# A change to a kernel

A Trainium2 kernel in raw Bass. Each change is traced through the code before it is run; then its result is given, and at the end why.

## The inputs

The reference program's inputs, by name, type and shape:

~~~text
r_dense_features: float32 [512, 128]
ids: int32 [512, 26]
tbl_0: float32 [1250, 128]
tbl_1: float32 [1000, 128]
tbl_2: float32 [1250, 128]
tbl_3: float32 [125000, 128]
tbl_4: float32 [12500, 128]
tbl_5: float32 [1000, 128]
tbl_6: float32 [12500, 128]
tbl_7: float32 [12500, 128]
tbl_8: float32 [1250, 128]
tbl_9: float32 [1250, 128]
tbl_10: float32 [1250, 128]
tbl_11: float32 [1000, 128]
tbl_12: float32 [12500, 128]
tbl_13: float32 [1250, 128]
tbl_14: float32 [12500, 128]
tbl_15: float32 [1250, 128]
tbl_16: float32 [1000, 128]
tbl_17: float32 [1000, 128]
tbl_18: float32 [1250, 128]
tbl_19: float32 [12500, 128]
tbl_20: float32 [12500, 128]
tbl_21: float32 [12500, 128]
tbl_22: float32 [1000, 128]
tbl_23: float32 [1250, 128]
tbl_24: float32 [1000, 128]
tbl_25: float32 [1000, 128]
W_top1: float32 [607, 512]
b_top1: float32 [512]
W_top2: float32 [512, 256]
b_top2: float32 [256]
W_top3: float32 [256, 1]
~~~

## The kernel

This version passes the check below. Lines that stand in the diff are not repeated here, as marked.

~~~python
from contextlib import ExitStack
import concourse.bass as bass
from concourse import mybir
F32 = mybir.dt.float32
BF16 = mybir.dt.bfloat16
F16 = mybir.dt.float16
I32 = mybir.dt.int32
I16 = mybir.dt.int16
ALU = mybir.AluOpType
ACT = mybir.ActivationFunctionType
P = 128
Q = 32
NQ = P // Q
HALF = Q // 2
FIELDS = 26
N = FIELDS + 1
FOLD = N // 2
# ... lines 18 to 34 stand in the diff
    return s >= 1 and s <= r < s + FOLD
def pair_row(r, s):
    if s == 0 and r <= FOLD:
        return None
    c = s - 1 if laid_over(r, s) else FOLD + s
    lo, hi = min(r, c), max(r, c)
    return None if lo == hi else lo * N - lo * (lo + 1) // 2 + hi - lo - 1
def dlrm(nc, dense, ids, ids_by_field, tables, chunked, w1, pair_weights, over_rows, b1, w2, b2, w3, out):
    batch = dense.shape[0]
    tiles = batch // P
    n1, n2 = w1.shape[1], w2.shape[1]
# ... lines 46 to 55 stand in the diff
            return ctx.enter_context(nc.sbuf_tensor(name, shape, dt))
        def bank(name):
            return ctx.enter_context(nc.psum_tensor(name, [P, 512], F32))
        def sem(name):
            return ctx.enter_context(nc.semaphore(name))
        ids_sb = sb("ids_sb", [P, tiles, FIELDS], I32)
        dense_sb = sb("dense_sb", [P, tiles, P])
        rows = sb("rows", [P, tiles, len(GATHERED), P])
# ... lines 64 to 79 stand in the diff
        w_again = sb("w_again", [P, n1])
        w2_sb = sb("w2_sb", [P, u1, n2])
        w3_sb = sb("w3_sb", [P, u2])
        b1_sb = sb("b1_sb", [P, u1])
        b2_sb = sb("b2_sb", [P, u2])
        ident = sb("ident", [P, P])
        ident16 = sb("ident16", [P, P], F16)
        turned = [bank(f"turned{i}") for i in range(2)]
# ... lines 88 to 97 stand in the diff
        gathered = {f: sem(f"gathered{f}") for f in GATHERED}
        weights_summed = sem("weights_summed")
        ident_cleared = sem("ident_cleared")
        ident_made = sem("ident_made")
# ... lines 102 to 108 stand in the diff
        onehot_made = sem("onehot_made")
        rows_picked = sem("rows_picked")
        picked_placed = sem("picked_placed")
        transposed = sem("transposed")
        placed = [sem(f"placed_from_bank{b}") for b in range(2)]
        gram_done = sem("gram_done")
        laid_under = sem("laid_under")
        laid_over_all = sem("laid_over_all")
        layer1_done = sem("layer1_done")
        relu1 = [sem("relu1_by_scalar"), sem("relu1_by_vector")]
        layer2_done = sem("layer2_done")
        relu2 = sem("relu2")
        layer3_done = sem("layer3_done")
        y_kept = sem("y_kept")
# ... lines 123 to 135 stand in the diff
        def _(sp):
# ... lines 137 to 152 stand in the diff
                         ).then_inc(weights_loaded, 16)
            sp.dma_start(b2_sb[:, :], b2.rearrange("(u p) -> p u", p=P), allow_slow_non_contiguous=True
                         ).then_inc(weights_loaded, 16)
            sp.dma_start(w3_sb[:, :], w3.rearrange("(u p) o -> p (u o)", p=P), allow_slow_non_contiguous=True
                         ).then_inc(weights_loaded, 16)
            sp.dma_start(w2_sb[:, :, :], w2.rearrange("(u p) n -> p u n", p=P)).then_inc(weights_loaded, 16)
            sp.wait_ge(y_kept, tiles)
            sp.dma_start(out.rearrange("s o -> o s"), y_sb[:, :, :].rearrange("o p t -> o (p t)")).then_inc(stored, 16)
            sp.wait_ge(stored, 16)
        @block.gpsimd
        def _(pool):
            pool.memset(ident[:, :], 0.0).then_inc(ident_cleared, 1)
# ... lines 165 to 176 stand in the diff
                        out=rows[:, t, n, :], out_offset=None, in_=tables[f],
# ... lines 178 to 193 stand in the diff
            dve.tensor_copy(ident16[:, :], ident[:, :]).then_inc(ident16_made, 1)
            dve.wait_ge(row_int_made, 1)
# ... lines 196 to 388 stand in the diff
                    last = pe.matmul(top[0][0:1, P:2 * P], w3_sb[:, v:v + 1], h2[:, v, :],
                                     start=(v == 0), stop=(v == u2 - 1))
                last.then_inc(layer3_done, 1)
# ... lines 392 to 449 stand in the diff
    import concourse.bacc as _bacc
    from concourse.bass_utils import run_bass_kernel_spmd as _run
    nc = _bacc.Bacc("TRN2", target_bir_lowering=False, num_devices=1)
    arrays, args = {}, {}
    for name in inputs:
        if name in [f"tbl_{f}" for f in FOUND]:
            continue
        a = _np.ascontiguousarray(inputs[name])
        arrays[f"in_{name}_dram"] = a
        args[name] = nc.dram_tensor(f"in_{name}_dram", a.shape, mybir.dt.from_np(a.dtype),
                                    kind="ExternalInput").ap()
    batch = inputs["r_dense_features"].shape[0]
    w1 = inputs["W_top1"]
    pair_weights = _np.zeros((P, RUN, w1.shape[1]), w1.dtype)
    over_rows = _np.zeros((P, RUN), _np.int32)
    for s in range(SLOTS):
        g, j = s // RUN, s % RUN
        for row in range(N):
            over_rows[Q * g + row, j] = laid_over(row, s)
# ... lines 469 to 488 stand in the diff
~~~

## The check

Each version is built for the chip and then run in the instruction-level simulator with its race detector on. The run must end, and the outputs must be finite and agree with the reference within bounds. A version can fail by a data race, a semaphore race, a deadlock, NaN or inf, wrong values, a read of memory that it has not written, or a refusal by the build. The simulator fills memory that was never written with NaN and refuses most reads of bytes that still belong to an earlier tile.

## Change 1, to the kernel above

~~~diff
--- before.py
+++ after.py
@@ -18,17 +18,16 @@
 SLOTS = N - FOLD
 RUN = -(-SLOTS // NQ)
 FOUND = [1, 5, 11, 16, 17, 22, 24, 25]
-LATE = 23
-CHUNKS = [8] * len(FOUND) + [10]
-GROUPS = [(7, 4), (3, 3), (0, 2), (21, 2), (13, 4), (19, 2), (11, 1), (24, 1)]
-GATHERED = [v - 1 for first, many in GROUPS for v in range(first, first + many) if v]
+CHUNKS = 8
+PIECES = 4
+GROUPS = [(7, 8, 9, 10), (3, 4, 5), (0, 1), (19, 20, 21, 22), (13, 14, 15, 16), (11, 24)]
+GATHERED = [v - 1 for group in GROUPS for v in group if v]
 assert sorted(FOUND + GATHERED) == list(range(FIELDS))
-WARM_UP = 24
-AFTER_PICK = {1: [(0, 0), (0, 1)], 2: [(0, 2), (0, 3)], 3: [(0, 4), (0, 5)], 4: [(0, 6), (0, 7)], 5: [(1, 0)],
-              6: [(1, 1), (1, 2)], 7: [(1, 3), (1, 4)]}
-def groups_before(t, n, b=None):
-    each = [len(GROUPS)] + [len(GROUPS) - 1] * (t - 1) if t else []
-    return sum(len([i for i in range(many) if b is None or i % 2 == b]) for many in each + [n])
+WARM_UP = (13, 10)
+def turn(t, n):
+    return t * len(GROUPS) + n
+def sample(h, q, m):
+    return h * P // 2 + q * HALF + m
 def quadrant_slots(g):
     return min(RUN, SLOTS - RUN * g)
 def laid_over(r, s):
@@ -46,10 +45,8 @@
     u1, u2 = n1 // P, n2 // P
     half = u1 // 2
     npair = N * (N - 1) // 2
-    found = FOUND + [LATE]
-    first_tile = [0] * len(FOUND) + [1]
-    width = [batch - P * t for t in first_tile]
-    made_rows = max(n * w for n, w in zip(CHUNKS, width))
+    words = CHUNKS * P
+    piece = words // PIECES
     ctx = ExitStack()
     with ctx:
         def sb(name, shape, dt=F32):
@@ -64,16 +61,17 @@
         vecs = sb("vecs", [P, tiles, P, N])
         dense_t = sb("dense_t", [P, tiles, P])
         pair_dots = sb("pair_dots", [P, 2, RUN, P])
-        h1 = sb("h1", [P, u1, P])
+        h1 = sb("h1", [P, 2, u1, P])
         h2 = sb("h2", [P, u2, P])
         y_sb = sb("y_sb", [1, P, tiles])
-        row_int = sb("row_int", [P, max(CHUNKS)], I32)
-        row = sb("row", [P, max(CHUNKS)])
-        table = [sb(f"table{m}", [P, chunks * P]) for m, chunks in enumerate(CHUNKS)]
-        rest = sb("rest", [P, 2, max(CHUNKS) * P])
-        low = sb("low", [P, 2, max(CHUNKS) * P], BF16)
-        wanted = sb("wanted", [P, len(found), batch], I16)
-        onehot = sb("onehot", [P, 2, made_rows], BF16)
+        row_int = sb("row_int", [P, CHUNKS], I32)
+        row = sb("row", [P, CHUNKS])
+        table = [sb(f"table{m}", [P, words]) for m in range(len(FOUND))]
+        rest = sb("rest", [P, 2, words])
+        low = sb("low", [P, 2, words], BF16)
+        ids16 = sb("ids16", [P, tiles, 1], F16)
+        wanted = sb("wanted", [P, len(FOUND), batch], I16)
+        onehot = sb("onehot", [P, 2, CHUNKS * batch], BF16)
         w_pair = sb("w_pair", [P, RUN, n1])
         over = sb("over", [P, RUN], I32)
         w_dense = sb("w_dense", [P, n1])
@@ -88,10 +86,11 @@
         gram = [bank(f"gram{i}") for i in range(2)]
         acc = [bank(f"acc{i}") for i in range(2)]
         top = [bank(f"top{i}") for i in range(2)]
-        picked = top
+        sent_ids, picked = acc[0], top
         ids_loaded = sem("ids_loaded")
         dense_loaded = sem("dense_loaded")
-        table_loaded = [sem(f"table_loaded{m}") for m in range(len(CHUNKS))]
+        pieces_loaded = [sem(f"piece{i}_loaded") for i in range(PIECES)]
+        table_loaded = [sem(f"table_loaded{m}") for m in range(len(FOUND))]
         w1_dense_loaded = sem("w1_dense_loaded")
         weights_loaded = sem("weights_loaded")
         over_loaded = sem("over_loaded")
@@ -102,7 +101,10 @@
         ident16_made = sem("ident16_made")
         row_int_made = sem("row_int_made")
         row_made = sem("row_made")
-        wanted_loaded = [sem("first_wanted_loaded"), sem("wanted_loaded")]
+        ids16_made = sem("ids16_made")
+        ids_sent = sem("ids_sent")
+        first_wanted_made = sem("first_wanted_made")
+        wanted_loaded = sem("wanted_loaded")
         grams_cleared = sem("grams_cleared")
         rest_made = sem("rest_made")
         low_made = sem("low_made")
@@ -123,13 +125,15 @@
         stored = sem("stored")
         WEIGHTS = 4 + RUN
         block = ctx.enter_context(nc.Block())
-        def chunks_before(m):
-            return sum(CHUNKS[:m])
-        def halves(m):
-            middle = CHUNKS[m] // 2
-            return [(0, middle), (middle, CHUNKS[m])]
+        def half_words(i):
+            return slice(i * words // 2, (i + 1) * words // 2)
+        def wait_table(eng, m, c):
+            if m:
+                eng.wait_ge(table_loaded[m], 16)
+            else:
+                eng.wait_ge(pieces_loaded[c * PIECES // CHUNKS], 16)
         def chunk_rows(m, c):
-            return onehot[:, m % 2, c * width[m]:(c + 1) * width[m]]
+            return onehot[:, m % 2, c * batch:(c + 1) * batch]
         def upper_half(words):
             return words.bitcast(BF16).rearrange("p (n h) -> p n h", h=2)[:, :, 1]
         @block.sync
@@ -137,16 +141,18 @@
             def load_table(m):
                 sp.dma_start(table[m][:, :], chunked[m]).then_inc(table_loaded[m], 16)
             sp.dma_start(ids_sb[:, :, :], ids.rearrange("(p t) f -> p t f", t=tiles)).then_inc(ids_loaded, 16)
-            sp.dma_start(wanted[:, 0:1, :], ids_by_field[0:1, :].partition_broadcast(P)).then_inc(wanted_loaded[0], 16)
-            load_table(0)
-            sp.dma_start(wanted[:, 1:, :], ids_by_field[1:, :].partition_broadcast(P)).then_inc(wanted_loaded[1], 16)
+            for i in range(PIECES):
+                sp.dma_start(table[0][:, i * piece:(i + 1) * piece], chunked[0][:, i * piece:(i + 1) * piece]
+                             ).then_inc(pieces_loaded[i], 16)
+            sp.dma_start(wanted[:, 1:, :], ids_by_field[1:, :].partition_broadcast(P)).then_inc(wanted_loaded, 16)
             load_table(1)
             sp.dma_start(dense_sb[:, :, :], dense.rearrange("(p t) d -> p t d", t=tiles)).then_inc(dense_loaded, 16)
+            load_table(2)
             sp.dma_start(over[:, :], over_rows).then_inc(over_loaded, 16)
-            for m in range(2, len(found)):
+            for m in range(3, len(FOUND)):
                 load_table(m)
-                if m < 2 + RUN:
-                    sp.dma_start(w_pair[:, m - 2, :], pair_weights[:, m - 2, :]).then_inc(weights_loaded, 16)
+            for j in range(RUN):
+                sp.dma_start(w_pair[:, j, :], pair_weights[:, j, :]).then_inc(weights_loaded, 16)
             sp.dma_start(w_dense[:, :], w1[0:P, :]).then_inc(w1_dense_loaded, 16)
             sp.dma_start(w_again[:, :], w1[P + npair:P + npair + P, :]).then_inc(w1_dense_loaded, 16)
             sp.dma_start(b1_sb[:, :], b1.rearrange("(u p) -> p u", p=P), allow_slow_non_contiguous=True
@@ -165,12 +171,10 @@
             pool.wait_ge(ident_cleared, 1)
             pool.affine_select(out=ident[:, :], in_=ident[:, :], compare_op=ALU.not_equal, fill=1.0, base=0,
                                pattern=[[-1, P]], channel_multiplier=1).then_inc(ident_made, 1)
-            pool.iota(row_int[:, :], pattern=[[P, max(CHUNKS)]], base=0, channel_multiplier=1).then_inc(row_int_made, 1)
+            pool.iota(row_int[:, :], pattern=[[P, CHUNKS]], base=0, channel_multiplier=1).then_inc(row_int_made, 1)
             pool.wait_ge(ids_loaded, 16)
             for t in range(tiles):
                 for n, f in enumerate(GATHERED):
-                    if t and f == LATE:
-                        continue
                     if t:
                         pool.wait_ge(gathered[f], 16 * t)
                     pool.indirect_dma_start(
@@ -178,16 +182,18 @@
                         in_offset=bass.IndirectOffsetOnAxis(ap=ids_sb[:, t, f:f + 1], axis=0),
                     ).then_inc(gathered[f], 16)
         def place(eng, copy, t, n):
-            first, many = GROUPS[n]
-            eng.wait_ge(transposed, groups_before(t, n) + 1)
-            src = turned[n % 2][:, 0:many * P].rearrange("d (n p) -> d n p", n=many)
-            if first == 0:
+            vs = GROUPS[n]
+            i = turn(t, n)
+            eng.wait_ge(transposed, i + 1)
+            src = turned[i % 2][:, 0:len(vs) * P].rearrange("d (n p) -> d n p", n=len(vs))
+            if vs[0] == 0:
                 copy(dense_t[:, t, :], src[:, 0, :])
-            copy(vecs[:, t, :, first:first + many].rearrange("d p n -> d n p"), src).then_inc(placed[n % 2], 1)
+            copy(vecs[:, t, :, vs[0]:vs[-1] + 1:vs[1] - vs[0]].rearrange("d p n -> d n p"), src).then_inc(placed[i % 2], 1)
         def gram_cells(h, q, first, many):
             return gram[h][Q * q:Q * q + Q, 0:HALF * N].rearrange("k (p c) -> k c p", c=N)[:, first:first + many, :]
         def dot_cells(t, h, q, g, first, many):
-            return pair_dots[Q * g:Q * g + Q, t % 2, first:first + many, Q * q + HALF * h:Q * q + HALF * h + HALF]
+            p = sample(h, q, 0)
+            return pair_dots[Q * g:Q * g + Q, t % 2, first:first + many, p:p + HALF]
         @block.vector
         def _(dve):
             dve.wait_ge(ident_made, 1)
@@ -196,193 +202,392 @@
             dve.tensor_copy(row[:, :], row_int[:, :]).then_inc(row_made, 1)
             for h in range(2):
                 dve.memset(gram[h][:, 0:HALF * N], 0.0).then_inc(grams_cleared, 1)
-            dve.wait_ge(row_made, 1)
-            for m in range(len(found)):
-                if m >= 2:
-                    dve.wait_ge(rows_picked, m - 1)
-                dve.wait_ge(wanted_loaded[min(m, 1)], 16)
-                for c in range(CHUNKS[m]):
-                    dve.tensor_scalar(chunk_rows(m, c), wanted[:, m, P * first_tile[m]:], row[:, c:c + 1], None,
-                                      ALU.is_equal).then_inc(onehot_made, 1)
-                dve.wait_ge(table_loaded[m], 16)
-                for lo, hi in halves(m):
-                    words = slice(lo * P, hi * P)
-                    dve.tensor_tensor(rest[:, m % 2, words], table[m][:, words], upper_half(table[m][:, words]),
-                                      ALU.subtract).then_inc(rest_made, 1)
-                for n, (lo, hi) in enumerate(halves(m)):
-                    words = slice(lo * P, hi * P)
-                    dve.wait_ge(rest_made, 2 * m + n + 1)
-                    dve.tensor_tensor(low[:, m % 2, words], rest[:, m % 2, words],
-                                      upper_half(rest[:, m % 2, words]), ALU.subtract).then_inc(low_made, 1)
-            dve.wait_ge(w1_dense_loaded, 32)
-            dve.tensor_tensor(w_dense[:, :], w_dense[:, :], w_again[:, :], ALU.add).then_inc(weights_summed, 1)
-            dve.wait_ge(weights_loaded, WEIGHTS * 16)
-            def lay_over(t):
-                for h in range(2):
-                    for q in range(NQ):
-                        dve.wait_ge(laid_under, (t * 2 + h) * NQ + q + 1)
-                        for g in range(NQ):
-                            j, w = int(g == 0), quadrant_slots(g)
-                            rows_over = over[Q * g:Q * g + Q, j:w].rearrange("k (j o) -> k j o", o=1)
-                            last = dve.copy_predicated(dot_cells(t, h, q, g, j, w - j),
-                                                       rows_over.to_broadcast([Q, w - j, HALF]),
-                                                       gram_cells(h, q, RUN * g + j - 1, w - j))
+            dve.wait_ge(ids_loaded, 16)
+            dve.tensor_copy(ids16[:, :, 0], ids_sb[:, :, FOUND[0]]).then_inc(ids16_made, 1)
+            def compare(m, c):
+                if c == 0:
+                    dve.wait_ge(row_made, 1)
+                    if m == 0:
+                        dve.wait_ge(first_wanted_made, 1)
+                    else:
+                        dve.wait_ge(wanted_loaded, 16)
+                    if m >= 2:
+                        dve.wait_ge(rows_picked, m - 1)
+                dve.tensor_scalar(chunk_rows(m, c), wanted[:, m, :], row[:, c:c + 1], None,
+                                  ALU.is_equal).then_inc(onehot_made, 1)
+            def take_rest(m, i):
+                wait_table(dve, m, i * CHUNKS // 2)
+                wait_table(dve, m, (i + 1) * CHUNKS // 2 - 1)
+                dve.tensor_tensor(rest[:, m % 2, half_words(i)], table[m][:, half_words(i)],
+                                  upper_half(table[m][:, half_words(i)]), ALU.subtract).then_inc(rest_made, 1)
+            def take_low(m, i):
+                dve.wait_ge(rest_made, 2 * m + i + 1)
+                dve.tensor_tensor(low[:, m % 2, half_words(i)], rest[:, m % 2, half_words(i)],
+                                  upper_half(rest[:, m % 2, half_words(i)]), ALU.subtract).then_inc(low_made, 1)
+            def sum_weights():
+                dve.wait_ge(w1_dense_loaded, 32)
+                dve.tensor_tensor(w_dense[:, :], w_dense[:, :], w_again[:, :], ALU.add).then_inc(weights_summed, 1)
+            def lay_over(t, h, q):
+                if t == 0:
+                    dve.wait_ge(over_loaded, 16)
+                dve.wait_ge(laid_under, (t * 2 + h) * NQ + q + 1)
+                for g in range(NQ):
+                    j, w = int(g == 0), quadrant_slots(g)
+                    rows_over = over[Q * g:Q * g + Q, j:w].rearrange("k (j o) -> k j o", o=1)
+                    last = dve.copy_predicated(dot_cells(t, h, q, g, j, w - j),
+                                               rows_over.to_broadcast([Q, w - j, HALF]),
+                                               gram_cells(h, q, RUN * g + j - 1, w - j))
+                if q == NQ - 1:
                     last.then_inc(laid_over_all, 1)
             def first_layer(t):
+                if t == 0:
+                    dve.wait_ge(weights_loaded, WEIGHTS * 16)
+                if t >= 2:
+                    dve.wait_ge(layer2_done, u2 * (t - 1))
                 dve.wait_ge(layer1_done, t * 2 + 2)
                 for u in range(half, u1):
-                    last = dve.tensor_scalar(h1[:, u, :], acc[u // half][:, u % half * P:(u % half + 1) * P],
+                    last = dve.tensor_scalar(h1[:, t % 2, u, :], acc[1][:, (u - half) * P:(u - half + 1) * P],
                                              b1_sb[:, u:u + 1], 0.0, ALU.add, ALU.max)
                 last.then_inc(relu1[1], 1)
             def keep(t):
                 dve.wait_ge(layer3_done, t + 1)
                 dve.tensor_copy(y_sb[0:1, :, t], top[0][0:1, P:2 * P]).then_inc(y_kept, 1)
-            dve.wait_ge(over_loaded, 16)
-            lay_over(0)
-            place(dve, dve.tensor_copy, 1, 6)
+            take_rest(0, 0)
+            take_rest(0, 1)
+            take_low(0, 0)
+            take_low(0, 1)
+            take_rest(1, 0)
+            take_rest(1, 1)
+            take_low(1, 0)
+            compare(0, 0)
+            compare(0, 1)
+            compare(0, 2)
+            compare(0, 3)
+            compare(0, 4)
+            compare(0, 5)
+            compare(0, 6)
+            compare(0, 7)
+            compare(1, 0)
+            compare(1, 1)
+            compare(1, 2)
+            compare(1, 3)
+            compare(1, 4)
+            compare(1, 5)
+            compare(1, 6)
+            compare(1, 7)
+            take_low(1, 1)
+            compare(2, 0)
+            compare(2, 1)
+            compare(2, 2)
+            compare(2, 3)
+            compare(2, 4)
+            take_rest(2, 0)
+            compare(2, 5)
+            compare(2, 6)
+            take_rest(2, 1)
+            compare(2, 7)
+            take_low(2, 0)
+            take_low(2, 1)
+            sum_weights()
+            compare(3, 0)
+            compare(3, 1)
+            compare(3, 2)
+            compare(3, 3)
+            compare(3, 4)
+            take_rest(3, 0)
+            compare(3, 5)
+            compare(3, 6)
+            take_rest(3, 1)
+            compare(3, 7)
+            take_low(3, 0)
+            take_low(3, 1)
+            compare(4, 0)
+            compare(4, 1)
+            compare(4, 2)
+            compare(4, 3)
+            compare(4, 4)
+            take_rest(4, 0)
+            compare(4, 5)
+            compare(4, 6)
+            take_rest(4, 1)
+            compare(4, 7)
+            take_low(4, 0)
+            take_low(4, 1)
+            compare(5, 0)
+            compare(5, 1)
+            compare(5, 2)
+            compare(5, 3)
+            compare(5, 4)
+            take_rest(5, 0)
+            compare(5, 5)
+            compare(5, 6)
+            take_rest(5, 1)
+            compare(5, 7)
+            take_low(5, 0)
+            take_low(5, 1)
+            compare(6, 0)
+            compare(6, 1)
+            compare(6, 2)
+            compare(6, 3)
+            compare(6, 4)
+            take_rest(6, 0)
+            compare(6, 5)
+            compare(6, 6)
+            take_rest(6, 1)
+            compare(6, 7)
+            take_low(6, 0)
+            take_low(6, 1)
+            compare(7, 0)
+            compare(7, 1)
+            compare(7, 2)
+            compare(7, 3)
+            compare(7, 4)
+            take_rest(7, 0)
+            compare(7, 5)
+            compare(7, 6)
+            take_rest(7, 1)
+            compare(7, 7)
+            take_low(7, 0)
+            take_low(7, 1)
+            lay_over(0, 0, 0)
+            lay_over(0, 0, 1)
+            lay_over(0, 0, 2)
+            lay_over(0, 0, 3)
+            lay_over(0, 1, 0)
+            lay_over(0, 1, 1)
             place(dve, dve.tensor_copy, 2, 0)
-            lay_over(1)
+            lay_over(0, 1, 2)
+            lay_over(1, 0, 0)
+            lay_over(0, 1, 3)
             place(dve, dve.tensor_copy, 2, 2)
+            lay_over(1, 0, 1)
+            lay_over(1, 0, 2)
+            lay_over(1, 0, 3)
+            lay_over(1, 1, 0)
+            lay_over(1, 1, 1)
+            lay_over(1, 1, 2)
             first_layer(0)
+            lay_over(1, 1, 3)
             place(dve, dve.tensor_copy, 2, 4)
-            place(dve, dve.tensor_copy, 2, 6)
+            first_layer(1)
+            lay_over(2, 0, 0)
+            lay_over(2, 0, 1)
+            place(dve, dve.tensor_copy, 3, 0)
+            lay_over(2, 0, 2)
+            lay_over(2, 1, 0)
+            lay_over(2, 0, 3)
+            place(dve, dve.tensor_copy, 3, 2)
+            lay_over(2, 1, 1)
+            lay_over(2, 1, 2)
+            lay_over(2, 1, 3)
             keep(0)
-            lay_over(2)
-            first_layer(1)
-            place(dve, dve.tensor_copy, 3, 0)
+            first_layer(2)
+            place(dve, dve.tensor_copy, 3, 4)
             keep(1)
-            first_layer(2)
-            place(dve, dve.tensor_copy, 3, 2)
-            place(dve, dve.tensor_copy, 3, 4)
-            place(dve, dve.tensor_copy, 3, 6)
+            lay_over(3, 0, 0)
+            lay_over(3, 0, 1)
+            lay_over(3, 0, 2)
+            lay_over(3, 0, 3)
+            lay_over(3, 1, 0)
+            lay_over(3, 1, 1)
+            lay_over(3, 1, 2)
+            lay_over(3, 1, 3)
             keep(2)
-            lay_over(3)
             first_layer(3)
             keep(3)
         @block.scalar
         def _(act):
             def copy(dst, src):
                 return act.activation(dst, src, ACT.Copy)
+            act.wait_ge(ids_sent, 1)
+            copy(wanted[:, 0, :], sent_ids[:, :]).then_inc(first_wanted_made, 1)
             def place_picked(m):
                 act.wait_ge(rows_picked, m + 1)
-                v = found[m] + 1
-                copy(vecs[:, first_tile[m]:, :, v].rearrange("d t p -> d (t p)"),
-                     picked[m % 2][:, 0:width[m]]).then_inc(picked_placed, 1)
-            for m in range(len(FOUND)):
-                place_picked(m)
-                for t, n in AFTER_PICK.get(m, []):
-                    place(act, copy, t, n)
-            act.wait_ge(weights_loaded, WEIGHTS * 16)
-            def lay_under(t):
-                for h in range(2):
-                    act.wait_ge(gram_done, t * 2 + h + 1)
-                    for q in range(NQ):
-                        for g in range(NQ):
-                            w = quadrant_slots(g)
-                            last = copy(dot_cells(t, h, q, g, 0, w), gram_cells(h, q, FOLD + RUN * g, w))
-                        last.then_inc(laid_under, 1)
+                copy(vecs[:, :, :, FOUND[m] + 1].rearrange("d t p -> d (t p)"), picked[m % 2][:, :]
+                     ).then_inc(picked_placed, 1)
+            def lay_under(t, h, q):
+                act.wait_ge(gram_done, t * 2 + h + 1)
+                if t >= 2:
+                    act.wait_ge(layer1_done, 2 * (t - 1))
+                for g in range(NQ):
+                    w = quadrant_slots(g)
+                    last = copy(dot_cells(t, h, q, g, 0, w), gram_cells(h, q, FOLD + RUN * g, w))
+                last.then_inc(laid_under, 1)
             def first_layer(t):
+                if t == 0:
+                    act.wait_ge(weights_loaded, WEIGHTS * 16)
+                if t >= 2:
+                    act.wait_ge(layer2_done, u2 * (t - 1))
                 act.wait_ge(layer1_done, t * 2 + 1)
                 for u in range(half):
-                    last = act.activation(h1[:, u, :], acc[u // half][:, u % half * P:(u % half + 1) * P], ACT.Relu,
+                    last = act.activation(h1[:, t % 2, u, :], acc[0][:, u * P:(u + 1) * P], ACT.Relu,
                                           bias=b1_sb[:, u:u + 1])
                 last.then_inc(relu1[0], 1)
-            def second_layer(t):
-                for v in range(u2):
-                    act.wait_ge(layer2_done, t * u2 + v + 1)
-                    act.activation(h2[:, v, :], top[v][:, 0:P], ACT.Relu, bias=b2_sb[:, v:v + 1]).then_inc(relu2, 1)
-            lay_under(0)
-            place_picked(len(FOUND))
+            def second_layer(t, v):
+                act.wait_ge(layer2_done, t * u2 + v + 1)
+                act.activation(h2[:, v, :], top[v][:, 0:P], ACT.Relu, bias=b2_sb[:, v:v + 1]).then_inc(relu2, 1)
+            place(act, copy, 0, 0)
+            place_picked(0)
+            place(act, copy, 0, 1)
+            place(act, copy, 0, 2)
+            place_picked(1)
+            place(act, copy, 0, 3)
+            place_picked(2)
+            place(act, copy, 0, 4)
+            place(act, copy, 0, 5)
+            place_picked(3)
+            place_picked(4)
+            place(act, copy, 1, 0)
+            place(act, copy, 1, 1)
+            place(act, copy, 1, 2)
+            place_picked(5)
+            place(act, copy, 1, 3)
+            place_picked(6)
+            place(act, copy, 1, 4)
+            place_picked(7)
             place(act, copy, 1, 5)
-            lay_under(1)
+            lay_under(0, 0, 0)
+            lay_under(0, 0, 1)
+            lay_under(0, 0, 2)
+            lay_under(0, 0, 3)
+            lay_under(0, 1, 0)
+            lay_under(0, 1, 1)
+            lay_under(0, 1, 2)
+            lay_under(0, 1, 3)
+            lay_under(1, 0, 0)
             place(act, copy, 2, 1)
+            lay_under(1, 0, 1)
+            lay_under(1, 0, 2)
+            lay_under(1, 0, 3)
+            lay_under(1, 1, 0)
+            lay_under(1, 1, 1)
+            lay_under(1, 1, 2)
+            place(act, copy, 2, 3)
+            lay_under(1, 1, 3)
             first_layer(0)
-            place(act, copy, 2, 3)
-            second_layer(0)
             place(act, copy, 2, 5)
-            lay_under(2)
             first_layer(1)
+            lay_under(2, 0, 0)
+            lay_under(2, 0, 1)
+            lay_under(2, 0, 2)
+            lay_under(2, 0, 3)
+            lay_under(2, 1, 0)
+            lay_under(2, 1, 1)
             place(act, copy, 3, 1)
-            second_layer(1)
+            lay_under(2, 1, 2)
+            lay_under(2, 1, 3)
+            second_layer(0, 1)
+            second_layer(0, 0)
             first_layer(2)
             place(act, copy, 3, 3)
-            second_layer(2)
+            second_layer(1, 0)
+            second_layer(1, 1)
             place(act, copy, 3, 5)
-            lay_under(3)
+            lay_under(3, 0, 0)
+            lay_under(3, 0, 1)
+            lay_under(3, 0, 2)
+            lay_under(3, 0, 3)
+            lay_under(3, 1, 0)
+            lay_under(3, 1, 1)
+            lay_under(3, 1, 2)
+            lay_under(3, 1, 3)
+            second_layer(2, 0)
+            second_layer(2, 1)
             first_layer(3)
-            second_layer(3)
+            second_layer(3, 0)
+            second_layer(3, 1)
         @block.tensor
         def _(pe):
-            def pick(m):
-                if m >= 2:
+            def send_first_ids():
+                pe.wait_ge(ids16_made, 1)
+                for t in range(tiles):
+                    last = pe.matmul(sent_ids[:, t * P:(t + 1) * P], ids16[:, t, 0:1].to_broadcast([P, P]),
+                                     ident16[:, :], start=True, stop=True)
+                last.then_inc(ids_sent, 1)
+            def pick_high(m, first, end):
+                if m >= 2 and first == 0:
                     pe.wait_ge(picked_placed, m - 1)
-                columns = picked[m % 2][:, 0:width[m]]
-                pe.wait_ge(table_loaded[m], 16)
-                for c in range(CHUNKS[m]):
-                    pe.wait_ge(onehot_made, chunks_before(m) + c + 1)
-                    pe.matmul(columns, upper_half(table[m][:, c * P:(c + 1) * P]), chunk_rows(m, c),
+                for c in range(first, end):
+                    wait_table(pe, m, c)
+                    pe.wait_ge(onehot_made, m * CHUNKS + c + 1)
+                    pe.matmul(picked[m % 2][:, :], upper_half(table[m][:, c * P:(c + 1) * P]), chunk_rows(m, c),
                               start=(c == 0), stop=False)
-                for n, (lo, hi) in enumerate(halves(m)):
-                    pe.wait_ge(rest_made, 2 * m + n + 1)
-                    for c in range(lo, hi):
-                        pe.matmul(columns, upper_half(rest[:, m % 2, c * P:(c + 1) * P]), chunk_rows(m, c),
-                                  start=False, stop=False)
-                for n, (lo, hi) in enumerate(halves(m)):
-                    pe.wait_ge(low_made, 2 * m + n + 1)
-                    for c in range(lo, hi):
-                        last = pe.matmul(columns, low[:, m % 2, c * P:(c + 1) * P], chunk_rows(m, c),
-                                         start=False, stop=(c == CHUNKS[m] - 1))
-                last.then_inc(rows_picked, 1)
+            def pick_rest(m, i):
+                pe.wait_ge(rest_made, 2 * m + i + 1)
+                for c in range(i * CHUNKS // 2, (i + 1) * CHUNKS // 2):
+                    pe.matmul(picked[m % 2][:, :], upper_half(rest[:, m % 2, c * P:(c + 1) * P]), chunk_rows(m, c),
+                              start=False, stop=False)
+            def pick_low(m, i):
+                pe.wait_ge(low_made, 2 * m + i + 1)
+                for c in range(i * CHUNKS // 2, (i + 1) * CHUNKS // 2):
+                    last = pe.matmul(picked[m % 2][:, :], low[:, m % 2, c * P:(c + 1) * P], chunk_rows(m, c),
+                                     start=False, stop=(c == CHUNKS - 1))
+                if i == 1:
+                    last.then_inc(rows_picked, 1)
             def transposes(t, n):
-                first, many = GROUPS[n]
-                if t or n >= 2:
-                    pe.wait_ge(placed[n % 2], groups_before(t, n, n % 2))
-                for v in range(first, first + many):
+                i = turn(t, n)
+                if i >= 2:
+                    pe.wait_ge(placed[i % 2], i // 2)
+                for k, v in enumerate(GROUPS[n]):
                     if v == 0:
                         pe.wait_ge(dense_loaded, 16)
                         src = dense_sb[:, t, :]
                     else:
                         pe.wait_ge(gathered[v - 1], 16 * (t + 1))
                         src = rows[:, t, GATHERED.index(v - 1), :]
-                    last = pe.transpose(turned[n % 2][:, (v - first) * P:(v - first + 1) * P], src, ident[:, :])
+                    last = pe.transpose(turned[i % 2][:, k * P:(k + 1) * P], src, ident[:, :])
                 last.then_inc(transposed, 1)
             def grams(t, h):
                 if h == 0:
-                    pe.wait_ge(picked_placed, len(FOUND) + int(t >= first_tile[-1]))
+                    pe.wait_ge(picked_placed, len(FOUND))
+                    pe.wait_ge(grams_cleared, 2)
                     for b in range(2):
-                        pe.wait_ge(placed[b], groups_before(t + 1, 0, b))
+                        pe.wait_ge(placed[b], (turn(t + 1, 0) + 1 - b) // 2)
                 if t:
                     pe.wait_ge(laid_over_all, t * 2 - 1 + h)
                 for m in range(HALF):
                     for q in range(NQ):
-                        p = Q * q + HALF * h + m
+                        p = sample(h, q, m)
                         last = pe.matmul(gram[h][Q * q:Q * q + N, m * N:(m + 1) * N],
                                          vecs[:, t, p, :], vecs[:, t, p, :], start=True, stop=True)
                 last.then_inc(gram_done, 1)
             def dense_products(t):
+                i = turn(t, [0 in vs for vs in GROUPS].index(True))
+                pe.wait_ge(placed[i % 2], i // 2 + 1)
+                if t == 0:
+                    pe.wait_ge(weights_summed, 1)
+                else:
+                    for relu in relu1:
+                        pe.wait_ge(relu, t)
                 for u in range(u1):
                     pe.matmul(acc[u // half][:, u % half * P:(u % half + 1) * P], w_dense[:, u * P:(u + 1) * P],
                               dense_t[:, t, :], start=(u % half == 0), stop=False, skip_group_check=True)
-            def pair_products(t):
+            def pair_products(t, e):
+                if t == 0:
+                    pe.wait_ge(weights_loaded, WEIGHTS * 16)
                 pe.wait_ge(laid_over_all, t * 2 + 2)
-                for u in range(u1):
+                for u in range(e * half, (e + 1) * half):
                     for j in range(RUN):
                         k = Q * sum(j < quadrant_slots(g) for g in range(NQ))
-                        last = pe.matmul(acc[u // half][:, u % half * P:(u % half + 1) * P],
+                        last = pe.matmul(acc[e][:, u % half * P:(u % half + 1) * P],
                                          w_pair[0:k, j, u * P:(u + 1) * P], pair_dots[0:k, t % 2, j, :],
                                          start=False, stop=(j == RUN - 1), skip_group_check=True)
-                    if u % half == half - 1:
-                        last.then_inc(layer1_done, 1)
-            def second_layer(t, e):
-                if t and e == 0:
+                last.then_inc(layer1_done, 1)
+            def second_layer_begun(t):
+                pe.wait_ge(picked_placed, len(FOUND))
+                if t:
                     pe.wait_ge(y_kept, t)
-                pe.wait_ge(relu1[e], t + 1)
+                pe.wait_ge(relu1[0], t + 1)
                 for v in range(u2):
-                    for u in range(e * half, (e + 1) * half):
-                        last = pe.matmul(top[v][:, 0:P], w2_sb[:, u, v * P:(v + 1) * P], h1[:, u, :],
-                                         start=(u == 0), stop=(u == u1 - 1))
-                    if e == 1:
-                        last.then_inc(layer2_done, 1)
+                    for u in range(half):
+                        pe.matmul(top[v][:, 0:P], w2_sb[:, u, v * P:(v + 1) * P], h1[:, t % 2, u, :],
+                                  start=(u == 0), stop=False)
+            def second_layer_ended(t, v):
+                pe.wait_ge(relu1[1], t + 1)
+                for u in range(half, u1):
+                    last = pe.matmul(top[v][:, 0:P], w2_sb[:, u, v * P:(v + 1) * P], h1[:, t % 2, u, :],
+                                     start=False, stop=(u == u1 - 1))
+                last.then_inc(layer2_done, 1)
             def third_layer(t):
                 for v in range(u2):
                     pe.wait_ge(relu2, t * u2 + v + 1)
@@ -392,58 +597,109 @@
             def warm_up(products):
                 for _ in range(products):
                     pe.matmul(turned[0][:, 0:P], ident16[:, :], ident16[:, :], start=True, stop=True)
-            def both_second_layers(t):
-                second_layer(t, 0)
-                second_layer(t, 1)
             pe.wait_ge(ident16_made, 1)
-            warm_up(WARM_UP)
-            for m in range(len(FOUND)):
-                pick(m)
-                for t, n in AFTER_PICK.get(m, []):
-                    transposes(t, n)
-            pe.wait_ge(grams_cleared, 2)
+            warm_up(WARM_UP[0])
+            send_first_ids()
+            warm_up(WARM_UP[1])
+            pick_high(0, 0, 8)
+            pick_rest(0, 0)
+            pick_rest(0, 1)
+            transposes(0, 0)
+            pick_low(0, 0)
+            pick_low(0, 1)
+            pick_high(1, 0, 8)
+            transposes(0, 1)
+            pick_rest(1, 0)
+            transposes(0, 2)
+            pick_rest(1, 1)
+            pick_low(1, 0)
+            pick_low(1, 1)
+            pick_high(2, 0, 8)
+            pick_rest(2, 0)
+            transposes(0, 3)
+            pick_rest(2, 1)
+            pick_low(2, 0)
+            pick_low(2, 1)
+            pick_high(3, 0, 8)
+            pick_rest(3, 0)
+            transposes(0, 4)
+            pick_rest(3, 1)
+            pick_low(3, 0)
+            pick_low(3, 1)
+            transposes(0, 5)
+            pick_high(4, 0, 8)
+            pick_rest(4, 0)
+            pick_rest(4, 1)
+            pick_low(4, 0)
+            pick_low(4, 1)
+            transposes(1, 0)
+            pick_high(5, 0, 8)
+            pick_rest(5, 0)
+            pick_rest(5, 1)
+            transposes(1, 1)
+            pick_low(5, 0)
+            transposes(1, 2)
+            pick_low(5, 1)
+            pick_high(6, 0, 8)
+            pick_rest(6, 0)
+            pick_rest(6, 1)
+            pick_low(6, 0)
+            transposes(1, 3)
+            pick_low(6, 1)
+            pick_high(7, 0, 8)
+            pick_rest(7, 0)
+            pick_rest(7, 1)
+            pick_low(7, 0)
+            transposes(1, 4)
+            pick_low(7, 1)
+            dense_products(0)
+            transposes(1, 5)
             grams(0, 0)
             grams(0, 1)
-            pick(len(FOUND))
-            transposes(1, 5)
-            transposes(1, 6)
-            pe.wait_ge(weights_summed, 1)
-            dense_products(0)
             transposes(2, 0)
             grams(1, 0)
-            grams(1, 1)
-            pe.wait_ge(weights_loaded, WEIGHTS * 16)
-            pair_products(0)
             transposes(2, 1)
             transposes(2, 2)
+            grams(1, 1)
+            pair_products(0, 0)
             transposes(2, 3)
+            pair_products(0, 1)
+            dense_products(1)
             transposes(2, 4)
-            both_second_layers(0)
-            dense_products(1)
-            pair_products(1)
+            pair_products(1, 0)
             transposes(2, 5)
-            transposes(2, 6)
-            third_layer(0)
+            pair_products(1, 1)
             grams(2, 0)
             grams(2, 1)
             transposes(3, 0)
+            second_layer_begun(0)
+            dense_products(2)
+            second_layer_ended(0, 0)
             transposes(3, 1)
-            both_second_layers(1)
-            dense_products(2)
-            pair_products(2)
+            second_layer_ended(0, 1)
+            transposes(3, 2)
+            third_layer(0)
+            pair_products(2, 0)
+            transposes(3, 3)
+            pair_products(2, 1)
+            second_layer_begun(1)
+            second_layer_ended(1, 0)
+            transposes(3, 4)
+            second_layer_ended(1, 1)
+            dense_products(3)
             third_layer(1)
-            transposes(3, 2)
-            transposes(3, 3)
-            both_second_layers(2)
-            transposes(3, 4)
             transposes(3, 5)
-            transposes(3, 6)
-            third_layer(2)
+            second_layer_begun(2)
             grams(3, 0)
             grams(3, 1)
-            dense_products(3)
-            pair_products(3)
-            both_second_layers(3)
+            second_layer_ended(2, 0)
+            second_layer_ended(2, 1)
+            third_layer(2)
+            pair_products(3, 0)
+            pair_products(3, 1)
+            second_layer_begun(3)
+            second_layer_ended(3, 0)
+            second_layer_ended(3, 1)
             third_layer(3)
 def kernel(**inputs):
     import numpy as _np
@@ -469,20 +725,20 @@
             if pair_row(row, s) is not None:
                 pair_weights[Q * g + row, j] = w1[P + pair_row(row, s)]
     laid_out = [("pair_weights", pair_weights), ("over_rows", over_rows)]
-    for f, chunks in zip(FOUND + [LATE], CHUNKS):
+    for f in FOUND:
         tbl = inputs[f"tbl_{f}"]
-        padded = _np.zeros((chunks * P, P), tbl.dtype)
+        padded = _np.zeros((CHUNKS * P, P), tbl.dtype)
         padded[:tbl.shape[0]] = tbl
         laid_out.append((f"chunks_{f}", _np.ascontiguousarray(
-            padded.reshape(chunks, P, P).transpose(1, 0, 2)).reshape(P, chunks * P)))
+            padded.reshape(CHUNKS, P, P).transpose(1, 0, 2)).reshape(P, CHUNKS * P)))
     ids_by_field = _np.ascontiguousarray(inputs["ids"], dtype=_np.int32).view(_np.int16)[:, ::2]
     laid_out.append(("ids_by_field", _np.ascontiguousarray(
-        ids_by_field.reshape(P, batch // P, FIELDS).transpose(2, 1, 0)[FOUND + [LATE]]).reshape(-1, batch)))
+        ids_by_field.reshape(P, batch // P, FIELDS).transpose(2, 1, 0)[FOUND]).reshape(-1, batch)))
     for name, a in laid_out:
         arrays[name] = a
         args[name] = nc.dram_tensor(name, a.shape, mybir.dt.from_np(a.dtype), kind="ExternalInput").ap()
     out = nc.dram_tensor("out_dram", (batch, 1), F32, kind="ExternalOutput").ap()
     dlrm(nc, args["r_dense_features"], args["ids"], args["ids_by_field"], [args.get(f"tbl_{f}") for f in range(FIELDS)],
-         [args[f"chunks_{f}"] for f in FOUND + [LATE]], args["W_top1"], args["pair_weights"], args["over_rows"], args["b_top1"], args["W_top2"], args["b_top2"], args["W_top3"], out)
+         [args[f"chunks_{f}"] for f in FOUND], args["W_top1"], args["pair_weights"], args["over_rows"], args["b_top1"], args["W_top2"], args["b_top2"], args["W_top3"], out)
     r = _run(nc, [arrays], core_ids=[0])
     return r.results[0]["out_dram"]
~~~

### Trace

1. The diff, in order.
 - Constants: `CHUNKS` becomes 8, table 0 gets four `PIECES`, `GROUPS` become tuples, `LATE` goes, `turn` and `sample` are new.
 - Buffers: `h1` doubles, `rest`/`low` are resized, `ids16` is new. `sent_ids` is `acc[0]`, `picked` stays `top`.
 - Semaphores: `pieces_loaded`, `ids16_made`, `ids_sent`, `first_wanted_made`; `wanted_loaded` is one.
 - SP: table 0 in pieces, the row `wanted[:, 0]` no longer loaded, order changed. Pool: gathers every tile of field 23.
 - `place`: `turned[i % 2]`, stepped columns of `vecs`. `dot_cells`/`grams`: sample order.
 - DVE, ACT and PE: loops become explicit lists of calls over `rest_made`, `low_made`, `onehot_made`, `rows_picked`, `laid_under`, `laid_over_all`, `layer1_done`, `relu1`, `layer2_done`, `relu2`.
 - Host: padding and field lists.

2. Groups. Found columns are v = 2, 6, 12, 17, 18, 23, 25, 26. The groups give 7–10, 3–5, 0–1, 19–22, 13–16, and 11, 24. Together that is 27 columns. The slice for the last is `11:25:13`, which gives 11 and 24. The largest group is 4·128 = 512 fp32, one bank. All of `vecs` is written.

3. First ids. `wanted[:, 0, :]` is no longer loaded; who writes it? PE forms out[m, n] = ids16[n, t] through `ident16`, ACT copies it to `wanted[:, 0, :]`, and `compare(0, 0)` waits `first_wanted_made` 1. Ids below 1024 are exact in fp16. The column is t·128 + p, the host's `transpose(2, 1, 0)` order. Each of the four matmuls has `start=True`, but none accumulates, so clearing bits in the bank harms nothing. Does `dense_products(0)` overwrite `acc[0]` before ACT has read it? PE waits `onehot_made` 1 first, which follows `first_wanted_made`. Closed.

4. Pieces. A piece is 256 words, a half 512. `take_rest(0, 0)` waits pieces 0 and 3·4//8 = 1; `take_rest(0, 1)` waits 2 and 3. `pick_high` waits c·4//8. These agree.

5. Pick counters. `take_rest` and `take_low` each run in (m, i) order, so 2m + i + 1 names the right half, even with `take_low(1, 1)` late. Compares run in order, so m·8 + c + 1 holds. Buffer reuse for m = 2: `compare(2, 0)` waits `rows_picked` 1 before any write to slot 0 of `onehot`, `rest` or `low`. For m = 7 the wait is 6, pick 5 done. Bank `top[m % 2]`: `pick_high(2)` waits `picked_placed` 1, `pick_high(7)` waits 6. Transposes interleaved within a pick write `turned`, another bank, so the open group's bits survive.

6. `turned` banks. i = 2 waits `placed[0]` 1, i = 11 waits `placed[1]` 5, i = 23 waits `placed[1]` 11; each is the placement two turns before. `placed[0]` passes from ACT to DVE at i = 12: PE's transposes there wait for 6, so ACT's increments are past. `grams(0, 0)` waits 3 and 3, `grams(2, 0)` 9 and 9. Correct.

7. Grams and layings. `sample` gives 64h + 16q + m, a bijection on 0..127, used in both `grams` and `dot_cells`. ACT's `lay_under` runs in (t, h, q) order, so `laid_under` counts fit. DVE takes (1, 0, 0) before (0, 1, 3): does that block? It needs `gram_done` 3, and `grams(1, 0)` needs only `laid_over_all` 1, made by (0, 0, 3). No cycle. `laid_over_all` increments still come as (0,0), (0,1), (1,0), (1,1), (2,0), (2,1). ACT and DVE share a gram bank only in different quadrants, which the Trainium skill's PSUM page calls safe. Reuse of `pair_dots` slot 0 at t = 2 waits `layer1_done` 2.

8. First and second layer. `dense_products(1)` waits both `relu1` at 1. `h1[:, t % 2]` at t = 2 waits `layer2_done` 2, second layer 0 complete. `second_layer_begun(0)` waits `picked_placed` 8 before writing `top`. Those hold.

9. `relu2`. PE's third layer has `pe.wait_ge(relu2, t * u2 + v + 1)` and then reads `h2[:, v, :]`, so count 1 must mean h2 slot 0. ACT's list has, for tile 0, `second_layer(0, 1)` and then `second_layer(0, 0)`. Each ends in `.then_inc(relu2, 1)`. The first call waits `layer2_done` 2 and writes `h2[:, 1, :]`, raising `relu2` to 1. PE's v = 0 matmul waits for exactly 1 and reads `h2[:, 0, :]`, whose write is the next ACT instruction. Does anything else order that write before the read?

10. Before `third_layer(0)` PE runs `second_layer_ended(0, 1)`, then `transposes(3, 2)`. The latter waits `placed[0]` 10 (DVE's `place(3, 0)`) and gathers. DVE's `place(3, 0)` depends on `laid_under` up to 18, earlier on ACT. No wait reaches past `second_layer(0, 0)`. So the read of `h2[:, 0, :]` by PE and its write by ACT are unordered.

11. A second conflict sits there: that matmul writes `top[0][0:1, P:2 * P]`, and `second_layer(0, 0)` reads `top[0][:, 0:P]`. These share a bank and quadrant 0 without order. The Trainium skill's PSUM page says a TensorE write and a ScalarE read of one bank × quadrant collide even at disjoint columns.

12. Is the place reached? `second_layer(0, 1)` needs `layer2_done` 2. PE gets there: `dense_products(2)` needs `relu1` at 2, and both engines finish `first_layer(1)` before work needing later PE output. ACT's `place(3, 1)` needs `transposed` 20, issued before `second_layer_ended(0, 1)`. So no deadlock precedes it. Tiles 1 to 3 call v = 0 then v = 1, matching the counts.

13. Weighing. The fault in steps 9 to 11 holds on every schedule: the count that PE awaits is met by the wrong half. On the first tile `h2[:, 0, :]` may still hold the NaN fill, so NaN or an unwritten read is a possible second face; the missing order itself is what the race detector would meet first. The forecast is a data race between PE's third layer and ACT's `second_layer(0, 0)`.

Verdict before the run: it fails with a data race (chance of passing: 4 in 100).

### Result

The version failed with a data race.

~~~text
RaceCondition: Single-core race (core 0)
READ(h2) without proper synchronization with prior op WRITE(h2) which is Activation instruction #129, but this READ is only synchronized with Activation instructions through #128.
Prior Instruction I-934 : ACT Activation wait:S[layer2_done]>=1 out=[dt.float32@h2_set:[[256, 128], [1, 128]]] in=[dt.float32@top0_set:[[512, 128], [1, 128]], dt.float32@b2_sb_set:[[2, 128], [1, 1]], 1, 0] func=ActivationFunctionType.Relu  update:S[relu2]++1
Current Instruction I-2018 :  PE Matmult wait:S[relu2]>=1 out=[dt.float32@top0_set+128:[[512, 1], [1, 128]]] in=[dt.float32@h2_set:[[256, 128], [1, 128]], dt.float32@w3_sb_set:[[2, 128], [1, 1]]] start_tensor_calc=True stop_tensor_calc=False tile_size=(128, 32) tile_position=(0, 0) 
~~~

## Trying a fix

Steps 9 and 10 found it. The unsynchronized WRITE(h2), Activation #129 (I-934, `layer2_done`>=1), is `second_layer(0, 0)`; PE's I-2018, waiting `relu2`>=1, is ordered only through #128, `second_layer(0, 1)`. Swapping the two ACT calls makes the count name the right half.

~~~diff
--- before.py
+++ after.py
@@ -477,6 +477,6 @@
             lay_under(2, 1, 2)
             lay_under(2, 1, 3)
+            second_layer(0, 0)
             second_layer(0, 1)
-            second_layer(0, 0)
             first_layer(2)
             place(act, copy, 3, 3)
~~~

With the swap, `relu2` 1 follows the write of `h2[:, 0, :]` and the read of `top[0]`, and 2 follows the other half. That also closes step 11. The waits become `layer2_done` 1 then 2, in PE's order, so no cycle appears. Tiles 1 to 3 already use this order. Later reuse of `h1`, `h2`, `pair_dots` and `acc` recounts well. What remains is a fault past this point that the stop hid. Chance of passing: 92 in 100.

The patched version passed the check.

The run confirms that with the two calls swapped the check passes; it was a run in the simulator, not on a chip. The patch cures the fault: no wait is added, and `relu2` again counts the slots in PE's order. It gives up only the reversed order of the two halves of tile 0. The printed calls for tiles 1 to 3 need no mending. The forecast held, and no second fault showed.

## Why change 1 failed

The rule comes from the code and the message: a counting semaphore tells how many increments came, not which write made them. Before the change, the loop `for v in range(u2):` in ACT's `second_layer` raised `relu2` in the order in which PE's third layer awaits it.

A chip would be harmed: engines synchronize only through semaphores, so PE may read slot 0 before its write, and the bank conflict of step 11 could occur as well.

The trace in hindsight. Step 9 decided it, and step 10 made sure that no other wait orders the read; the message names that very pair. Step 12 argued that the place is reached and step 13 that the missing order would be met before NaN; the result bears out both. The bank conflict of step 11 follows from the failing code but is not named by the message. The patched version lacks it: `relu2` at 1 then follows the scalar read of `top[0]`.

To carry over. When calls that raise one shared counting semaphore are put in a new order, as when a loop over slots is unrolled by hand, check for each count that the consumer awaits that the calls which make up that count include every slot that it then uses. Where the consumer awaits the full count before it uses any slot, the order of the calls within that count is free.
